# A change to a kernel

A Trainium2 kernel in raw Bass. Each change is traced through the code before it is run; then its result is given, and at the end why.

## The inputs

From the reference program:

~~~python
kernel_name = 'mk_macaron_d1_jaxref_r8_70c780'
~~~

The reference program's inputs, by name, type and shape:

~~~text
L0_attn_x: float32 [4, 1024, 128]
L0_attn_Wq: float32 [128, 128]
L0_attn_bq: float32 [128]
L0_attn_Wk: float32 [128, 128]
L0_attn_bk: float32 [128]
L0_attn_Wv: float32 [128, 128]
L0_attn_bv: float32 [128]
L0_attn_Wp: float32 [128, 128]
L0_attn_bp: float32 [128]
L0_ffn_wqkv: float32 [2, 128, 1536]
L0_ffn_q_scale: float32 [2, 64]
L0_ffn_k_scale: float32 [2, 64]
L0_ffn_wo: float32 [2, 512, 128]
L0_ffn_ln_g: float32 [2, 128]
L0_ffn_ln_b: float32 [2, 128]
L0_ffn_w1: float32 [2, 128, 682]
L0_ffn_b1: float32 [2, 682]
L0_ffn_w2: float32 [2, 341, 128]
L0_ffn_b2: float32 [2, 128]
~~~

## The kernel

This version passes the check below. Parts that the changes do not touch are left out, as marked.

~~~python
from contextlib import ExitStack
import numpy as np
import concourse.bass as bass
from concourse import mybir
FP32 = mybir.dt.float32
BF16 = mybir.dt.bfloat16
ALU = mybir.AluOpType
ACT = mybir.ActivationFunctionType
AX = mybir.AxisListType
P = 128
B, T, C = 4, 1024, 128
NT = T // P
LAYERS = 2
FH, FD, WIN = 8, 64, 64
PAIRS = FH // 2
INNER = FH * FD
HID = int(C * 4 * 2 / 3)
CH = 3
HC = -(-HID // CH)
QK_SCALE = 8.0
H, DH = 16, 8
QUADS = H // 4
PARTS = 3
# ... lines 24 to 32 left out
MROWS = 4 * DH
MASKED = -1e30
def rotary_tables():
    half = np.arange(0, FD, 2, dtype=np.float32)
# ... lines 37 to 42 left out
    scale = (base[None, :].astype(np.float64) ** power[:, None]).astype(np.float32)
    scale = np.concatenate([scale, scale], axis=-1)
    cos, sin = np.cos(freqs), np.sin(freqs)
    sign = np.concatenate([-np.ones(FD // 2), np.ones(FD // 2)]).astype(np.float32)
    out = np.empty((2, T, 2, FD), np.float32)
    out[0, :, 0] = cos * scale * np.float32(QK_SCALE)
    out[1, :, 0] = sin * scale * sign * np.float32(QK_SCALE)
# ... lines 50 to 58 stand in the diff
    c[:, C_CENTRE:C_CENTRE + P] = np.eye(P) - 1.0 / P
    i, j = np.arange(WIN)[:, None], np.arange(WIN)[None]
    causal, back = j <= i, i <= j
    rows = np.empty((2, 2, WIN, P), np.float32)
# ... lines 63 to 72 stand in the diff
        self.used_semaphores = []
def semaphore(nc, m, ctx, name):
    handle = ctx.enter_context(nc.semaphore(name))
# ... lines 76 to 87 left out
class LayerNorm:
    def __init__(self, nc, m, ctx, name, dst):
        self.nc, self.m, self.dst = nc, m, dst
        self.sq, self.log_var, self.rstd = (
            ctx.enter_context(nc.sbuf_tensor(f"{name}_{n}", [P, 2, 512], FP32)) for n in ("sq", "log_var", "rstd"))
# ... lines 93 to 110 left out
    def scalar(self, act):
        nc, m, N = self.nc, self.m, B * T // 512
        nc.scalar.preload_act_table_set("natural_log_exp_and_others")
        for n in range(N + 1):
# ... lines 115 to 119 left out
            if n >= 1:
                k = n - 1
                act.wait_ge(self.varred, k + 1)
                nc.scalar.activation(self.log_var[:, k % 2, :], m.bank[4 + k % 2][:, :], ACT.Ln,
                                     bias=m.eps[:, :]).then_inc(self.logged, 1)
# ... lines 125 to 127 left out
                nc.scalar.activation(self.rstd[:, k % 2, :], self.log_var[:, k % 2, :], ACT.Exp,
                                     scale=-0.5).then_inc(self.rstd_ready, 1)
# ... lines 130 to 148 left out
def setup_phase(nc, m, a, dst, binary, small_in, aw_in):
    ctx = ExitStack()
    with ctx:
        def sb(name, shape, dt=FP32):
            return ctx.enter_context(nc.sbuf_tensor(name, shape, dt))
        def sem(name):
            return semaphore(nc, m, ctx, name)
        x_rows = sb("su_x_rows", [P, B * NT, C])
        consts = sb("su_consts", [P, C_END])
# ... lines 158 to 162 left out
        zeroed = sem("su_zeroed")
# ... lines 164 to 173 left out
        ready = sem("su_ready")
# ... lines 175 to 224 left out
        def _(act):
            for q, name in enumerate(("L0_ffn_q_scale", "L0_ffn_k_scale")):
                rows = a[name].rearrange("(a l) d -> a l d", a=1)
# ... lines 228 to 232 left out
            act.dma_start(base[:, :, :, :, :], a["rot"].rearrange("a p t q d -> p a t q d")).then_inc(t_in, 16)
# ... lines 234 to 236 left out
        @block.vector
        def _(dve):
            dve.wait_ge(c_in, 16)
# ... lines 240 to 248 stand in the diff
            dve.wait_ge(aw_in, 16 * 4)
            nc.vector.tensor_reduce(total[:, :], w[:, :, :], AX.X, ALU.add, apply_absolute_value=True)
            nc.vector.tensor_scalar(positive[:, :, :], w[:, :, :], 0.0, None, ALU.is_gt).then_inc(summed, 1)
# ... lines 252 to 302 left out
def ffn_phase(nc, m, name):
    ctx = ExitStack()
    with ctx:
        def sb(n, shape, dt=FP32):
            return ctx.enter_context(nc.sbuf_tensor(f"{name}_{n}", shape, dt))
        def sem(n):
            return semaphore(nc, m, ctx, f"{name}_{n}")
        hT = sb("hT", [P, B, P])
        rot = [sb(f"rot{b}", [P, 2 * INNER]) for b in range(B)]
        rot2 = [sb(f"rot2{i}", [P, 2 * INNER]) for i in range(2)]
        sq = [sb(f"sq{i}", [P, 2 * INNER]) for i in range(2)]
        ss = sb("ss", [P, B, 2 * FH])
# ... lines 315 to 328 stand in the diff
        x1 = sb("x1", [P, B, P + 1])
        h2 = sb("h2", [P, B, P])
        hn = sb("hn", [P, B * P])
        u = sb("u", [HC, CH, B * P])
        zeroed, ht_staged, x1_zero, x1_before = (
            sem(s) for s in ("zeroed", "ht_staged", "x1_zero", "x1_before"))
# ... lines 335 to 349 stand in the diff
        block = ctx.enter_context(nc.Block())
        qk_pair = m.psum[:, 0:2, :]
        def pair(b):
            return m.psum[:, 2 + 2 * (b % 2):4 + 2 * (b % 2), :]
# ... lines 354 to 357 left out
        class Tile:
# ... lines 359 to 361 left out
            def cur(self, b):
                return self.it * B + (B + b + 1)
            def prev(self, b):
                return self.it * B + (b + 1)
            def now(self):
                return self.it + 2
            def before(self):
                return self.it + 1
            def chunk(self, k):
                return self.it * CH + (k + 1)
            def copied(self, copies=1):
                return self.it * (16 * copies) + 16 * copies
        def tile(it):
            return Tile(it // NT, it % NT, it)
        def turns(engine, turn, before_layer=None):
            turn(None, None, tile(0))
            turn(tile(0), None, tile(1))
            for l in range(LAYERS):
# ... lines 380 to 382 left out
                with engine.Fori(0, NT - 2 if last else NT) as t:
                    def ahead(k):
                        it = t + (l * NT + k)
                        return Tile(l, t + k, it) if last else Tile(it // NT, it % NT, it)
                    turn(ahead(1), Tile(l, t, t + l * NT), ahead(2))
            turn(tile(LAYERS * NT - 1), tile(LAYERS * NT - 2), None)
# ... lines 389 to 399 stand in the diff
                for i in range(2):
                    last = nc.tensor.matmul(qk_pair[:, i, :], hT[:, b, :],
# ... lines 402 to 474 stand in the diff
                                 start=True, stop=True).then_inc(cen_ready, 1)
            def variance(f, n):
                if n:
                    pe.wait_ge(v_evicted, n.cur(B - 1))
                pe.wait_ge(csq_ready, f.now())
# ... lines 480 to 490 left out
            def project_down(f, alone=False):
                for k in range(CH):
                    if alone or k == 0:
                        pe.wait_ge(u_ready, f.chunk(k if alone else CH - 1))
                    last = nc.tensor.matmul(G_BANK[:, :], m.w_all[0:HC, f.l, 512 + 2 * CH * HC + k * P:512 + 2 * CH * HC + (k + 1) * P],
                                            u[:, k, :], start=k == 0, stop=k == CH - 1)
# ... lines 497 to 553 stand in the diff
            for b in range(B):
                act.sem_inc(vmix_done[b], 16)
            def squares(n, b):
                act.wait_ge(qk_ready, n.cur(b))
                act.wait_ge(ss_ready, n.cur(b) - 2)
# ... lines 559 to 565 stand in the diff
                act.wait_ge(vmix_done[b], n.copied())
                nc.scalar.activation(v_cur[b][:, :, 0:FD], V_BANK[:, :].rearrange("p (h d) -> p h d", h=FH),
                                     ACT.Copy).then_inc(v_evicted, 1)
            def norms(n, b):
# ... lines 570 to 587 stand in the diff
            def deviation(f):
                act.wait_ge(var_ready, f.now())
                nc.scalar.activation(hn[:, :], A_BANK[:, :], ACT.Ln, bias=m.eps[:, :]).then_inc(lv_ready, 1)
                act.wait_ge(lv_ready, f.now())
                nc.scalar.activation(hn[:, :], hn[:, :], ACT.Exp, scale=-0.5).then_inc(rstd_ready, 1)
            def gelu(f, k, alone=False):
# ... lines 594 to 659 stand in the diff
            nc.vector.memset(x1[:, :, :], 0.0).then_inc(x1_zero, 1)
            dve.sem_inc(out_done, NT)
            def before_layer(l):
                dve.wait_ge(out_done, l * NT + NT)
                dve.wait_ge(x1_zero, l + 1)
                nc.vector.memset(x1[:, :, P:P + 1], 0.0).then_inc(x1_zero, 1)
# ... lines 666 to 673 stand in the diff
                two = m.tab[:, bass.ds(n.l * (2 * NT) + n.t + NT, 1), :].rearrange("p a (q d) -> p (a q) d", q=2).unsqueeze(2).broadcast_to([P, 2, FH, FD])
                dst = rot2[b % 2][:, :].rearrange("p (q h d) -> p q h d", q=2, h=FH)
                for i in range(2):
                    last = nc.vector.tensor_tensor(dst[:, :, :, 32 * i:32 * i + 32], qk[:, :, :, 32 - 32 * i:64 - 32 * i],
# ... lines 678 to 705 stand in the diff
                out = pair(b)[:, :, 0:4 * (FD + 1)].rearrange("p a (h d) -> p a h d", h=4)
                nc.vector.reciprocal(rden[:, b, :].rearrange("p (a h) -> p a h", a=2), out[:, :, :, FD]).then_inc(rd_ready, 1)
                dve.wait_ge(rd_ready, n.cur(b))
                dve.wait_ge(ot_ready, n.cur(b) - 2)
                nc.vector.tensor_tensor(o[b % 2][:, :].rearrange("p (a h d) -> p a h d", a=2, h=4), out[:, :, :, 0:FD],
                                        rden[:, b, :].rearrange("p (a h) -> p a h", a=2).unsqueeze(3).broadcast_to([P, 2, 4, FD]),
                                        ALU.mult).then_inc(o_ready, 1)
            def add_attention(f):
                x_in = m.xs[:, f.l, :, bass.ds(f.t * P + 1, P)]
                dve.wait_ge(x1_zero, 1)
                dve.wait_ge(out_done, f.it + NT)
                nc.vector.tensor_copy(x1[:, :, 0:1], x1[:, :, P:P + 1]).then_inc(x1_before, 1)
                dve.wait_ge(x1_before, f.it + 1)
                dve.wait_ge(wo_ready, f.now())
                nc.vector.tensor_tensor(x1[:, :, 1:P + 1], G_BANK[:, :].rearrange("p (b t) -> p b t", b=B),
                                        x_in, ALU.add).then_inc(x1_done, 1)
                dve.wait_ge(x1_done, f.now())
                nc.vector.tensor_copy(h2[0:64, :, :], x1[0:64, :, 1:P + 1])
                nc.vector.tensor_copy(h2[64:128, :, :], x1[64:128, :, 0:P]).then_inc(h2_staged, 1)
# ... lines 725 to 732 left out
            def add_gated(f):
# ... lines 734 to 736 left out
                nc.vector.scalar_tensor_tensor(x_out, G_BANK[:, :].rearrange("p (b t) -> p b t", b=B), m.b2_all[:, f.l:f.l + 1],
                                               x1[:, :, 1:P + 1], ALU.add, ALU.add).then_inc(out_done, 1)
                if f.l == LAYERS - 1:
                    x = m.X[:, :].rearrange("p (b t) -> p b t", b=B)[:, :, bass.ds(f.t * P, P)]
                    dve.wait_ge(x1_zero, 1)
                    dve.wait_ge(out_done, f.it + NT + 1)
# ... lines 743 to 865 stand in the diff
        if isinstance(b, int):
            v = scratch[which, b:b + 1, :, :, 4 * j:4 * j + 4, :]
# ... lines 868 to 872 left out
    for i in range(PARTS):
        rows = slice(i * PARTS * DH, (i + 1) * PARTS * DH)
        sp.dma_start(K[rows, :, :].rearrange("p h t -> p (h t)"),
                     quad(1)[i * DH:(i + 1) * DH].unsqueeze(0).broadcast_to([PARTS, DH, 4 * T])).then_inc(done, 16)
def load_max_stacks(sp, scratch, Qm, Km, b, j, done):
    def head(which, h):
# ... lines 879 to 881 left out
    for h in range(4):
        group = slice(32 * h, 32 * h + 32)
        sp.dma_start(Qm[group, :], head(0, h).unsqueeze(0).broadcast_to([2, 2 * DH, T])).then_inc(done, 16)
        for i in range(2):
            half = slice(32 * h + 16 * i, 32 * h + 16 * i + 16)
            sp.dma_start(Km[half, :], head(1, h)[i * DH:(i + 1) * DH].unsqueeze(0).broadcast_to([2, DH, T])).then_inc(done, 16)
def project_phase(nc, m, a, stream, V, Y, Q, K, Qm, Km, scratch, binary):
    N = B * T // 512
    ctx = ExitStack()
    with ctx:
        def sb(n, shape, dt=FP32):
            return ctx.enter_context(nc.sbuf_tensor(f"prj_{n}", shape, dt))
        def sem(n):
            return semaphore(nc, m, ctx, f"prj_{n}")
# ... lines 896 to 899 left out
        def part(u, i):
# ... lines 901 to 906 left out
        qk_ready, part1, rest_ready, part2, part3, v_ready, v_done = (
            sem(s) for s in ("qk_ready", "part1", "rest_ready", "part2", "part3", "v_ready", "v_done"))
        stored = [[sem(f"stored{b}{i}") for i in range(2)] for b in range(B)]
        third_stored = [[sem(f"third_stored{b}{i}") for i in range(2)] for b in range(B)]
        stacks, zeroed = sem("stacks"), sem("zeroed")
# ... lines 912 to 1034 left out
        def sb(n, shape, dt=FP32):
            return ctx.enter_context(nc.sbuf_tensor(f"att_{n}", shape, dt))
        def sem(n):
            return semaphore(nc, m, ctx, f"att_{n}")
        vq = [sb(f"vq{s}", [P, NT, 4, DH + 1]) for s in range(SLOTS)]
        Qm, Km = Qm + [sb("Qm2", [P, T], BF16)], Km + [sb("Km2", [P, T], BF16)]
        probs = [sb(f"probs{r}", [P, 4, 512]) for r in range(2)]
        neg_half = sb("neg_half", [P, SLOTS, 32, 2])
        neg_max = sb("neg_max", [P, 2, 16])
# ... lines 1044 to 1132 left out
            def scores(q, u, e):
                qc, kt = u // NT, u % NT
                pe.wait_ge(e_done, q.pairs(u, e))
                for h in (2 * e, 2 * e + 1):
                    last = nc.tensor.matmul(e_slot(e)[:, h % 2, :], K[q.slot()][:, h, kt * P:(kt + 1) * P],
                                            Q[q.slot()][:, h, qc * 512:(qc + 1) * 512], start=True, stop=True)
                last.then_inc(e_filled, 1)
# ... lines 1140 to 1222 left out
            def stage(q, ahead):
                k = q.n + ahead
                src = V[:, bass.ds(k // QUADS * NT, NT), bass.ds(k % QUADS * 32, 32)].rearrange("p t (h d) -> p t h d", h=4)
                nc.vector.tensor_copy(vq[q.slot(ahead)][:, :, :, 0:DH], src).then_inc(v_staged, 1)
# ... lines 1227 to 1281 left out
        def sem(n):
            return semaphore(nc, m, ctx, f"outp_{n}")
# ... lines 1284 to 1316 left out
def store_phase(nc, m, a):
    ctx = ExitStack()
    with ctx:
        rows = ctx.enter_context(nc.sbuf_tensor("st_rows", [P, B * NT, C], FP32))
# ... lines 1321 to 1344 left out
def build(nc, a):
    ctx = ExitStack()
    with ctx:
        m = Memory()
        def sb(name, shape, dt=FP32):
            return ctx.enter_context(nc.sbuf_tensor(name, shape, dt))
# ... lines 1351 to 1359 left out
        m.tab = sb("tab", [P, LAYERS * 2 * NT, 2 * FD])
        m.ident = sb("ident", [P, P])
        m.centre = sb("centre", [P, P])
# ... lines 1363 to 1371 stand in the diff
            return m.xs[:, 0, n // 2, 1 + (n % 2) * 512:1 + (n % 2 + 1) * 512]
        small_in, aw_in = (ctx.enter_context(nc.semaphore(name)) for name in ("small_in", "aw_in"))
# ... lines 1374 to 1377 left out
        with ExitStack() as branch:
            m.att_w, m.att_bias, m.bv_row, V, Y = (
                branch.enter_context(nc.sbuf_tensor(name, shape, FP32)) for name, shape in (
# ... lines 1381 to 1414 left out
~~~

## The check

Each version is built for the chip and then run in the instruction-level simulator with its race detector on. The run must end, and the outputs must be finite and agree with the reference within bounds. A version can fail by a data race, a semaphore race, a deadlock, NaN or inf, wrong values, a read of memory that it has not written, or a refusal by the build. The simulator fills memory that was never written with NaN and refuses most reads of bytes that still belong to an earlier tile.

## Change 1, to the kernel above

~~~diff
--- before.py
+++ after.py
@@ -50,9 +50,8 @@
     out[0, :, 1] = cos / scale
     out[1, :, 1] = sin / scale * sign
     return np.ascontiguousarray(out.reshape(2, NT, P, 2, FD).transpose(0, 2, 1, 3, 4))
-C_ID, C_CENTRE, C_MASK_Q = 0, P, 2 * P
-C_MASK_K = C_MASK_Q + 4 * P
-C_END = C_MASK_K + 2 * WIN
+C_ID, C_CENTRE, C_MASK = 0, P, 2 * P
+C_END = C_MASK + 2 * P
 def constants():
     c = np.zeros((P, C_END), np.float32)
     c[:, C_ID:C_ID + P] = np.eye(P)
@@ -63,10 +62,7 @@
     for later in range(2):
         rows[later, 0] = np.concatenate([np.where(back & bool(later), 0, MASKED), np.where(causal, 0, MASKED)], axis=1)
         rows[later, 1] = np.concatenate([np.where(back, 0, MASKED), np.where(causal, 0, MASKED)], axis=1)
-    for head in range(2):
-        c[head * WIN:(head + 1) * WIN, C_MASK_Q:C_MASK_K] = rows.transpose(2, 0, 1, 3).reshape(WIN, 4 * P)
-    for k, mask in enumerate((rows[0, 0], rows[1, 0])):
-        c[:, C_MASK_K + k * WIN:C_MASK_K + (k + 1) * WIN] = mask.T
+    c[:, C_MASK:] = rows.reshape(2, P, P).transpose(1, 0, 2).reshape(P, 2 * P)
     return c
 class Memory:
     def __init__(self):
@@ -240,9 +236,7 @@
             nc.vector.tensor_copy(m.ident[:, :], consts[:, C_ID:C_ID + P])
             nc.vector.tensor_copy(m.centre[:, :], consts[:, C_CENTRE:C_CENTRE + P])
             nc.vector.tensor_copy(m.ident_b[:, :], consts[:, C_ID:C_ID + P])
-            nc.vector.memset(m.ones_b[:, :], 1.0)
-            nc.vector.tensor_copy(m.mask_q[:, :, :], consts[:, C_MASK_Q:C_MASK_K].rearrange("p (a n) -> p a n", a=2))
-            nc.vector.tensor_copy(m.mask_k[:, :, :], consts[:, C_MASK_K:C_MASK_K + 2 * WIN].rearrange("p (a n) -> p a n", a=2)).then_inc(ready, 1)
+            nc.vector.tensor_copy(m.mask[:, :, :], consts[:, C_MASK:].rearrange("p (a n) -> p a n", a=2)).then_inc(ready, 1)
             for n in range(B * NT // 4):
                 dve.wait_ge(x_tr, n + 1)
                 nc.vector.tensor_copy(m.X[:, n * 512:(n + 1) * 512], m.bank[n % 4][:, :]).then_inc(x_ev, 1)
@@ -315,14 +309,13 @@
         ssc = sb("ssc", [P, B, 2 * FH])
         log_ss = sb("log_ss", [P, B, 2 * FH])
         rnorm = sb("rnorm", [P, B, 2 * FH])
-        q_pad = [sb(f"q_pad{b}", [P, PAIRS, 2, 2, WIN]) for b in range(B)]
-        k_blk = [sb(f"k_blk{b}", [P, PAIRS, 3, WIN]) for b in range(B)]
-        q_rnd = [sb(f"q_rnd{i}", [P, PAIRS, 2, 2, WIN], BF16) for i in range(2)]
-        k_rnd = [sb(f"k_rnd{i}", [P, PAIRS, 3, WIN], BF16) for i in range(2)]
+        tiny = sb("tiny", [P, 2 * FH])
+        qkT = [sb(f"qkT{b}", [P, 2, PAIRS, 3 * WIN]) for b in range(B)]
+        neg_max = sb("neg_max", [P, B, FH])
+        shift = sb("shift", [P, B, FH])
+        probsT = [sb(f"probsT{i}", [P, FH, P]) for i in range(2)]
         v_cur = [sb(f"v_cur{b}", [P, FH, FD + 1]) for b in range(B)]
         v_mix = [sb(f"v_mix{b}", [P, FH, FD + 1]) for b in range(B)]
-        neg_max = sb("neg_max", [P, B, PAIRS * 2])
-        diag = [sb(f"diag{i}", [P, 2, PAIRS, P], BF16) for i in range(2)]
         rden = sb("rden", [P, B, FH])
         o = [sb(f"o{i}", [P, INNER]) for i in range(2)]
         oT = sb("oT", [P, 4, B, P])
@@ -335,15 +328,15 @@
         kprev_done, vprev_done, vmix_done = ([sem(f"{s}{b}") for b in range(B)]
                                              for s in ("kprev_done", "vprev_done", "vmix_done"))
         per_b = ("qk_ready", "v_ready", "sq_ready", "ss_ready", "ssc_ready", "rn_log", "rn_ready",
-                 "rot_done", "add_done", "qkn_ready", "tr_ready", "qk_evicted", "rounded",
-                 "v_evicted", "s_ready", "max_ready", "d_ready", "st_ready", "p_ready",
-                 "pv_ready", "rd_ready", "o_ready", "ot_ready", "ot_evicted")
+                 "rot_done", "add_done", "k_ready", "tr_ready", "qk_evicted", "v_evicted", "s_ready",
+                 "max_ready", "shift_ready", "p_ready", "pt_ready", "pt_evicted", "pv_ready", "rd_ready",
+                 "o_ready", "ot_ready", "ot_evicted")
+        (qk_ready, v_ready, sq_ready, ss_ready, ssc_ready, rn_log, rn_ready,
+         rot_done, add_done, k_ready, tr_ready, qk_evicted, v_evicted, s_ready,
+         max_ready, shift_ready, p_ready, pt_ready, pt_evicted, pv_ready, rd_ready,
+         o_ready, ot_ready, ot_evicted) = [sem(s) for s in per_b]
         per_it = ("wo_ready", "x1_done", "h2_staged", "cen_ready", "csq_ready", "var_ready",
                   "lv_ready", "rstd_ready", "hn_ready", "w2_ready", "out_done")
-        (qk_ready, v_ready, sq_ready, ss_ready, ssc_ready, rn_log, rn_ready,
-         rot_done, add_done, qkn_ready, tr_ready, qk_evicted, rounded,
-         v_evicted, s_ready, max_ready, d_ready, st_ready, p_ready,
-         pv_ready, rd_ready, o_ready, ot_ready, ot_evicted) = [sem(s) for s in per_b]
         (wo_ready, x1_done, h2_staged, cen_ready, csq_ready, var_ready,
          lv_ready, rstd_ready, hn_ready, w2_ready, out_done) = [sem(s) for s in per_it]
         a_ready, g_ready, gelu_done, u_ready = sem("a_ready"), sem("g_ready"), sem("gelu_done"), sem("u_ready")
@@ -389,11 +382,11 @@
             turn(None, tile(LAYERS * NT - 1), None)
         @block.tensor
         def _(pe):
-            for s in (qk_ready, v_ready, tr_ready, s_ready, st_ready, pv_ready, ot_ready):
+            for s in (qk_ready, v_ready, tr_ready, s_ready, pt_ready, pv_ready, ot_ready):
                 pe.sem_inc(s, B)
             for s in (wo_ready, cen_ready, var_ready, w2_ready):
                 pe.sem_inc(s, 1)
-            def project(n, b, f=None):
+            def project_qk(n, b):
                 pe.wait_ge(ht_staged, n.copied(2))
                 pe.wait_ge(rot_done, n.cur(b) - 1)
                 pe.wait_ge(sq_ready, n.cur(b) - 1)
@@ -402,73 +395,67 @@
                                             m.wqkv[:, bass.ds(n.l, 1), i * INNER:(i + 1) * INNER].rearrange("p a n -> p (a n)"),
                                             start=True, stop=True)
                 last.then_inc(qk_ready, 1)
-                if b:
-                    pe.wait_ge(v_evicted, n.cur(b) - 1)
-                elif f:
-                    pe.wait_ge(u_ready, f.chunk(CH - 1))
+            def project_v(n, b):
+                pe.wait_ge(v_evicted, n.cur(b) - 1)
                 nc.tensor.matmul(V_BANK[:, :], hT[:, b, :],
                                  m.wqkv[:, bass.ds(n.l, 1), 2 * INNER:3 * INNER].rearrange("p a n -> p (a n)"),
                                  start=True, stop=True).then_inc(v_ready, 1)
             def turn_qk(n, b):
-                pe.wait_ge(qkn_ready, n.cur(b))
+                pe.wait_ge(k_ready, n.cur(b))
                 pe.wait_ge(ot_evicted, n.cur(b) - 2)
                 for i in range(8):
                     last = nc.tensor.transpose(pair(b)[:, i // 4, (i % 4) * P:(i % 4 + 1) * P],
                                                rot[b][:, i * P:(i + 1) * P], m.ident[:, :])
                 last.then_inc(tr_ready, 1)
             def scores(n, b):
-                pe.wait_ge(rounded, n.cur(b))
-                for i in range(2):
-                    nc.tensor.matmul(pair(b)[:, i, :].rearrange("p (j n) -> p j n", j=2), m.ident_b[:, :],
-                                     m.mask_q[:, bass.ds(n.later, 1), :].broadcast_to([P, 2, 2 * P]),
+                pe.wait_ge(qk_evicted, n.cur(b))
+                for h2 in range(2):
+                    nc.tensor.matmul(pair(b)[:, h2, :].rearrange("p (j n) -> p j n", j=PAIRS), m.ident_b[:, :],
+                                     m.mask[:, bass.ds(n.later, 1), :].broadcast_to([P, PAIRS, P]),
                                      start=True, stop=False, skip_group_check=True)
                 for j in range(PAIRS):
-                    for w in range(2):
-                        o_ = (j % 2 * 2 + w) * P
-                        last = nc.tensor.matmul(
-                            pair(b)[:, j // 2, o_:o_ + P], q_rnd[b % 2][:, j, w, :, :].rearrange("p h i -> p (h i)"),
-                            k_rnd[b % 2][:, j, w:w + 2, :].rearrange("p a j -> p (a j)"),
-                            start=False, stop=True, skip_group_check=True)
+                    for h2 in range(2):
+                        for w in range(2):
+                            half = slice(FD * h2, FD * h2 + FD)
+                            last = nc.tensor.matmul(
+                                pair(b)[WIN * w:WIN * (w + 1), h2, j * P:(j + 1) * P],
+                                qkT[b][half, 0, j, WIN * (w + 1):WIN * (w + 2)],
+                                qkT[b][half, 1, j, WIN * w:WIN * (w + 2)],
+                                start=False, stop=True, skip_group_check=True)
                 last.then_inc(s_ready, 1)
-            def scores_turned(n, b):
-                pe.wait_ge(d_ready, n.cur(b))
-                for w in range(2):
-                    mask = m.mask_k[:, bass.ds(n.later, 1), :] if w == 0 else m.mask_k[:, 1:2, :]
-                    nc.tensor.matmul(pair(b)[:, w, :].rearrange("p (h i) -> p h i", h=FH), m.ident_b[:, :],
-                                     mask.broadcast_to([P, FH, WIN]),
-                                     start=True, stop=False, skip_group_check=True)
-                    nc.tensor.matmul(pair(b)[:, w, :], m.ones_b[:, :], diag[b % 2][:, w, :, :].rearrange("p j i -> p (j i)"),
-                                     start=False, stop=False, skip_group_check=True)
-                    for j in range(PAIRS):
-                        last = nc.tensor.matmul(
-                            pair(b)[:, w, j * P:(j + 1) * P], k_blk[b][:, j, w:w + 2, :].rearrange("p a j -> p (a j)"),
-                            q_pad[b][:, j, w, :, :].rearrange("p h i -> p (h i)"),
-                            start=False, stop=True, skip_group_check=True)
-                last.then_inc(st_ready, 1)
+            def turn_probs(n, b):
+                pe.wait_ge(p_ready, n.cur(b))
+                for h in range(FH):
+                    last = nc.tensor.transpose(pair(b)[:, h // 4, (h % 4) * P:(h % 4 + 1) * P],
+                                               rot[b][:, h * P:(h + 1) * P], m.ident[:, :])
+                last.then_inc(pt_ready, 1)
             def outputs(n, b):
-                pe.wait_ge(p_ready, n.cur(b))
+                pe.wait_ge(pt_evicted, n.cur(b))
                 pe.wait_ge(v_evicted, n.cur(b))
                 pe.wait_ge(vmix_done[b], n.copied() + 16)
                 pe.wait_ge(vprev_done[b], n.copied())
-                probs = rot[b][:, :].rearrange("p (w h i) -> p w h i", w=2, h=FH)
                 for h in range(FH):
                     for w in range(2):
                         last = nc.tensor.matmul(
                             pair(b)[WIN * w:WIN * (w + 1), h // 4, (h % 4) * (FD + 1):(h % 4 + 1) * (FD + 1)],
-                            probs[:, w, h, :], (v_cur if w else v_mix)[b][:, h, :], start=True, stop=True)
+                            probsT[b % 2][:, h, WIN * w:WIN * (w + 1)], (v_cur if w else v_mix)[b][:, h, :],
+                            start=True, stop=True)
                 last.then_inc(pv_ready, 1)
             def turn_outputs(n, b):
                 pe.wait_ge(o_ready, n.cur(b))
                 for i in range(4):
                     last = nc.tensor.transpose(pair(b)[:, 0, i * P:(i + 1) * P], o[b % 2][:, i * P:(i + 1) * P], m.ident[:, :])
                 last.then_inc(ot_ready, 1)
-            def project_out(f):
-                pe.wait_ge(ot_evicted, f.cur(B - 1))
-                pe.wait_ge(out_done, f.it + NT)
-                for k in range(4):
+            def project_out(f, part):
+                if part == 0:
+                    pe.wait_ge(ot_evicted, f.cur(B - 1))
+                    pe.wait_ge(out_done, f.it + NT)
+                for k in (2 * part, 2 * part + 1):
                     last = nc.tensor.matmul(G_BANK[:, :], m.w_all[:, f.l, k * P:(k + 1) * P],
-                                            oT[:, k, :, :].rearrange("p b t -> p (b t)"), start=k == 0, stop=k == 3)
-                last.then_inc(wo_ready, 1)
+                                            oT[:, k, :, :].rearrange("p b t -> p (b t)"), start=k == 0, stop=k == 3,
+                                            skip_group_check=True)
+                if part == 1:
+                    last.then_inc(wo_ready, 1)
             def centre(f):
                 pe.wait_ge(h2_staged, f.now())
                 nc.tensor.matmul(G_BANK[:, :], m.centre[:, :], h2[:, :, :].rearrange("p b t -> p (b t)"),
@@ -497,57 +484,78 @@
                 last.then_inc(w2_ready, 1)
             def turn(n, f, x):
                 if n:
-                    turn_qk(n, 0)
+                    project_qk(n, 3)
                     turn_qk(n, 1)
-                    project(n, 2)
-                if f:
-                    project_out(f)
-                if n:
-                    scores(n, 0)
+                    turn_probs(n, 0)
+                if f:
+                    project_out(f, 0)
+                if n:
                     scores(n, 1)
+                    outputs(n, 0)
+                    project_v(n, 3)
+                if f:
+                    project_out(f, 1)
+                if n:
+                    turn_outputs(n, 0)
+                if x:
+                    project_qk(x, 0)
+                if n:
+                    turn_qk(n, 2)
                 if f:
                     centre(f)
                 if n:
-                    project(n, 3)
-                    scores_turned(n, 0)
+                    turn_probs(n, 1)
+                    scores(n, 2)
                 if f:
                     variance(f, n)
                 if n:
-                    scores_turned(n, 1)
-                    outputs(n, 0)
-                if f:
+                    outputs(n, 1)
+                if x:
+                    if f:
+                        pe.wait_ge(lv_ready, f.now())
+                    project_v(x, 0)
+                if n:
+                    turn_outputs(n, 1)
+                if f:
+                    if x:
+                        pe.wait_ge(v_evicted, x.cur(0))
                     gated(f, 0, n is None)
-                if n:
-                    outputs(n, 1)
-                    turn_outputs(n, 0)
+                if x:
+                    project_qk(x, 1)
+                if n:
+                    turn_qk(n, 3)
+                    turn_probs(n, 2)
+                    scores(n, 3)
                 if f:
                     gated(f, 1, n is None)
                 if n:
-                    turn_outputs(n, 1)
-                    turn_qk(n, 2)
-                    turn_qk(n, 3)
+                    outputs(n, 2)
                 if f:
                     gated(f, 2, n is None)
-                if x:
-                    project(x, 0, f)
-                if n:
-                    scores(n, 2)
-                    scores(n, 3)
+                if n:
+                    turn_outputs(n, 2)
+                if x:
+                    project_qk(x, 2)
+                    if f:
+                        pe.wait_ge(u_ready, f.chunk(CH - 1))
+                    project_v(x, 1)
+                    turn_qk(x, 0)
                 if f:
                     project_down(f, n is None)
-                if x:
-                    project(x, 1)
-                if n:
-                    scores_turned(n, 2)
-                    scores_turned(n, 3)
-                    outputs(n, 2)
+                if n:
+                    turn_probs(n, 3)
+                if x:
+                    scores(x, 0)
+                if n:
                     outputs(n, 3)
-                    turn_outputs(n, 2)
+                if x:
+                    project_v(x, 2)
+                if n:
                     turn_outputs(n, 3)
             turns(pe, turn)
         @block.scalar
         def _(act):
-            for s in (sq_ready, v_evicted, rn_log, rn_ready, qk_evicted, p_ready, ot_evicted):
+            for s in (sq_ready, v_evicted, rn_log, rn_ready, qk_evicted, p_ready, pt_evicted, ot_evicted):
                 act.sem_inc(s, B)
             for s in (csq_ready, lv_ready, rstd_ready):
                 act.sem_inc(s, 1)
@@ -559,7 +567,7 @@
                 nc.scalar.activation(sq[b % 2][:, :], qk_pair, ACT.Square).then_inc(sq_ready, 1)
             def values(n, b):
                 if isinstance(n.it, int):
-                    act.wait_ge(zeroed, 1)
+                    act.wait_ge(zeroed, 2)
                 act.wait_ge(v_ready, n.cur(b))
                 act.wait_ge(pv_ready, n.prev(b))
                 act.wait_ge(vprev_done[b], n.copied())
@@ -570,18 +578,33 @@
                 act.wait_ge(ssc_ready, n.cur(b))
                 nc.scalar.activation(log_ss[:, b, :], ssc[:, b, :], ACT.Ln).then_inc(rn_log, 1)
                 act.wait_ge(rn_log, n.cur(b))
-                act.wait_ge(qkn_ready, n.prev(b))
+                act.wait_ge(k_ready, n.prev(b))
+                act.wait_ge(p_ready, n.prev(b))
                 nc.scalar.activation(rnorm[:, b, :], log_ss[:, b, :], ACT.Exp, scale=-0.5).then_inc(rn_ready, 1)
             def evict_qk(n, b):
                 if isinstance(n.it, int):
-                    act.wait_ge(zeroed, 2)
+                    act.wait_ge(zeroed, 1)
                 act.wait_ge(tr_ready, n.cur(b))
-                act.wait_ge(st_ready, n.prev(b))
+                act.wait_ge(s_ready, n.prev(b))
                 act.wait_ge(kprev_done[b], n.copied())
-                nc.scalar.activation(k_blk[b][:, :, 1:3, :], pair(b)[:, 1, :].rearrange("p (j w i) -> p j w i", j=PAIRS, w=2), ACT.Copy)
-                qt = pair(b)[:, 0, :].rearrange("p (j w i) -> p j w i", j=PAIRS, w=2)
-                nc.scalar.activation(q_pad[b][0:64, :, :, 0, :], qt[0:64], ACT.Copy)
-                nc.scalar.activation(q_pad[b][64:128, :, :, 1, :], qt[64:128], ACT.Copy).then_inc(qk_evicted, 1)
+                nc.scalar.activation(qkT[b][:, :, :, WIN:3 * WIN], pair(b).rearrange("p q (j i) -> p q j i", j=PAIRS),
+                                     ACT.Copy).then_inc(qk_evicted, 1)
+            def exponentials(n, b):
+                act.wait_ge(shift_ready, n.cur(b))
+                for h in range(FH):
+                    last = nc.scalar.activation(rot[b][:, h * P:(h + 1) * P], pair(b)[:, h % 2, (h // 2) * P:(h // 2 + 1) * P],
+                                                ACT.Exp, bias=shift[:, b, h:h + 1], scale=rnorm[:, b, h:h + 1])
+                last.then_inc(p_ready, 1)
+            def evict_probs(n, b):
+                act.wait_ge(pt_ready, n.cur(b))
+                act.wait_ge(pv_ready, n.cur(b) - 2)
+                nc.scalar.activation(probsT[b % 2][:, :, :].rearrange("p h t -> p (h t)"),
+                                     pair(b).rearrange("p a n -> p (a n)"), ACT.Copy).then_inc(pt_evicted, 1)
+            def evict_outputs(n, b):
+                act.wait_ge(ot_ready, n.cur(b))
+                act.wait_ge(wo_ready, n.before())
+                nc.scalar.activation(oT[:, :, b, :], pair(b)[:, 0, :].rearrange("p (k t) -> p k t", k=4),
+                                     ACT.Copy).then_inc(ot_evicted, 1)
             def square_centred(f):
                 act.wait_ge(cen_ready, f.now())
                 nc.scalar.activation(hn[:, :], G_BANK[:, :], ACT.Square).then_inc(csq_ready, 1)
@@ -594,66 +617,69 @@
                 act.wait_ge(g_ready, f.chunk(k))
                 nc.scalar.activation(u[:, k, :], ag_banks(k, alone)[1][0:HC, :], ACT.Gelu,
                                      bias=m.b1_all[:, f.l, CH + k:CH + k + 1]).then_inc(gelu_done, 1)
-            def exponentials(n, b):
-                act.wait_ge(st_ready, n.cur(b))
-                nc.scalar.activation(rot[b][:, :].rearrange("p (w n) -> p w n", w=2), pair(b), ACT.Exp).then_inc(p_ready, 1)
-            def evict_outputs(n, b):
-                act.wait_ge(ot_ready, n.cur(b))
-                act.wait_ge(wo_ready, n.before())
-                nc.scalar.activation(oT[:, :, b, :], pair(b)[:, 0, :].rearrange("p (k t) -> p k t", k=4),
-                                     ACT.Copy).then_inc(ot_evicted, 1)
             def turn(n, f, x):
                 if not n:
                     nc.scalar.preload_act_table_set("natural_log_exp_and_others")
                 if n:
-                    evict_qk(n, 0)
+                    squares(n, 3)
                     evict_qk(n, 1)
-                    squares(n, 2)
-                    values(n, 2)
-                    norms(n, 2)
+                    evict_probs(n, 0)
+                    exponentials(n, 1)
+                    values(n, 3)
+                    norms(n, 3)
+                    evict_outputs(n, 0)
+                if x:
+                    squares(x, 0)
+                if n:
+                    evict_qk(n, 2)
                 if f:
                     square_centred(f)
                 if n:
-                    squares(n, 3)
-                    values(n, 3)
-                    exponentials(n, 0)
+                    evict_probs(n, 1)
                 if f:
                     deviation(f)
                 if n:
-                    norms(n, 3)
-                    exponentials(n, 1)
-                if f:
-                    gelu(f, 0, n is None)
-                if n:
-                    evict_outputs(n, 0)
-                if f:
-                    gelu(f, 1, n is None)
-                if n:
-                    evict_outputs(n, 1)
-                    evict_qk(n, 2)
-                    evict_qk(n, 3)
-                if f:
-                    gelu(f, 2, n is None)
-                    if n:
-                        nc.scalar.preload_act_table_set("natural_log_exp_and_others")
-                if x:
-                    squares(x, 0)
+                    exponentials(n, 2)
+                if x:
                     values(x, 0)
                     norms(x, 0)
+                if n:
+                    evict_outputs(n, 1)
+                if f:
+                    gelu(f, 0, n is None)
+                if x:
                     squares(x, 1)
+                if n:
+                    evict_qk(n, 3)
+                    evict_probs(n, 2)
+                if f:
+                    gelu(f, 1, n is None)
+                    gelu(f, 2, n is None)
+                if n:
+                    evict_outputs(n, 2)
+                if f and n:
+                    nc.scalar.preload_act_table_set("natural_log_exp_and_others")
+                if x:
+                    norms(x, 1)
+                if n:
+                    exponentials(n, 3)
+                if x:
                     values(x, 1)
-                if n:
-                    exponentials(n, 2)
-                if x:
-                    norms(x, 1)
-                if n:
-                    exponentials(n, 3)
-                    evict_outputs(n, 2)
+                    evict_qk(x, 0)
+                    squares(x, 2)
+                if n:
+                    evict_probs(n, 3)
+                if x:
+                    exponentials(x, 0)
+                    values(x, 2)
+                if n:
                     evict_outputs(n, 3)
+                if x:
+                    norms(x, 2)
             turns(act, turn)
         @block.vector
         def _(dve):
-            for s in (ss_ready, ssc_ready, rot_done, qkn_ready, rounded, max_ready, rd_ready, o_ready):
+            for s in (ss_ready, rot_done, max_ready, rd_ready, o_ready):
                 dve.sem_inc(s, B)
             for s in (x1_done, h2_staged, hn_ready):
                 dve.sem_inc(s, 1)
@@ -666,8 +692,8 @@
                 dve.wait_ge(x1_zero, l + 2)
             def rotate(n, b):
                 qk = qk_pair.rearrange("p q (h d) -> p q h d", h=FH)
-                dve.wait_ge(sq_ready, n.cur(b))
-                dve.wait_ge(pv_ready, n.prev(b))
+                dve.wait_ge(qk_ready, n.cur(b))
+                dve.wait_ge(pt_ready, n.prev(b))
                 one = m.tab[:, bass.ds(n.l * (2 * NT) + n.t, 1), :].rearrange("p a (q d) -> p (a q) d", q=2).unsqueeze(2).broadcast_to([P, 2, FH, FD])
                 nc.vector.tensor_tensor(rot[b][:, :].rearrange("p (q h d) -> p q h d", q=2, h=FH), qk, one, ALU.mult)
                 dve.wait_ge(add_done, n.cur(b) - 2)
@@ -678,28 +704,15 @@
                                                    two[:, :, :, 32 * i:32 * i + 32], ALU.mult)
                 last.then_inc(rot_done, 1)
             def sums(n, b):
+                dve.wait_ge(sq_ready, n.cur(b))
+                dve.wait_ge(ssc_ready, n.prev(b))
                 nc.vector.tensor_reduce(ss[:, b, :], sq[b % 2][:, :].rearrange("p (h d) -> p h d", d=FD),
                                         AX.X, ALU.add).then_inc(ss_ready, 1)
-                dve.wait_ge(ss_ready, n.cur(b))
-                dve.wait_ge(rn_log, n.prev(b))
-                nc.vector.tensor_scalar(ssc[:, b, :], ss[:, b, :], 1e-24, None, ALU.max).then_inc(ssc_ready, 1)
-            def normalise(n, b):
-                dve.wait_ge(add_done, n.cur(b))
-                dve.wait_ge(rn_ready, n.cur(b))
-                r = rot[b][:, :].rearrange("p (h d) -> p h d", d=FD)
-                nc.vector.tensor_tensor(r, r, rnorm[:, b, :].unsqueeze(2).broadcast_to([P, 2 * FH, FD]),
-                                        ALU.mult).then_inc(qkn_ready, 1)
-            def round_qk(n, b):
-                dve.wait_ge(qk_evicted, n.cur(b))
-                dve.wait_ge(s_ready, n.cur(b) - 2)
-                nc.vector.tensor_copy(q_rnd[b % 2][:, :, :, :, :].rearrange("p j w h i -> p (j w h i)"),
-                                      q_pad[b][:, :, :, :, :].rearrange("p j w h i -> p (j w h i)"))
-                dve.wait_ge(kprev_done[b], n.copied())
-                nc.vector.tensor_copy(k_rnd[b % 2][:, :, :, :].rearrange("p j a i -> p (j a i)"),
-                                      k_blk[b][:, :, :, :].rearrange("p j a i -> p (j a i)")).then_inc(rounded, 1)
             def maximum(n, b):
                 dve.wait_ge(s_ready, n.cur(b))
-                nc.vector.tensor_reduce(neg_max[:, b, :], pair(b).rearrange("p a (h j) -> p (a h) j", h=4),
+                dve.wait_ge(shift_ready, n.prev(b))
+                nc.vector.tensor_reduce(neg_max[:, b, :].rearrange("p (j a) -> p a j", a=2),
+                                        pair(b).rearrange("p a (j n) -> p a j n", j=PAIRS),
                                         AX.X, ALU.max, negate=True).then_inc(max_ready, 1)
             def divide(n, b):
                 dve.wait_ge(pv_ready, n.cur(b))
@@ -743,123 +756,140 @@
                     nc.vector.scalar_tensor_tensor(x, x_out, 0.5, x, ALU.mult, ALU.add)
             def turn(n, f, x):
                 if n:
-                    round_qk(n, 0)
-                    round_qk(n, 1)
-                    rotate(n, 2)
-                if f:
-                    add_attention(f)
-                if n:
-                    maximum(n, 0)
-                    sums(n, 2)
-                    maximum(n, 1)
-                    normalise(n, 2)
                     rotate(n, 3)
                     sums(n, 3)
+                    maximum(n, 1)
+                    divide(n, 0)
+                if f:
+                    add_attention(f)
+                if x:
+                    rotate(x, 0)
+                    sums(x, 0)
+                if n:
+                    maximum(n, 2)
+                    divide(n, 1)
                 if f:
                     scale_centred(f)
-                if n:
-                    normalise(n, 3)
-                    divide(n, 0)
+                if x:
+                    rotate(x, 1)
                 if f:
                     gate(f, 0, n is None)
-                if n:
-                    divide(n, 1)
+                if x:
+                    sums(x, 1)
+                if n:
+                    maximum(n, 3)
                 if f:
                     gate(f, 1, n is None)
                 if n:
-                    round_qk(n, 2)
+                    divide(n, 2)
                 if f:
                     gate(f, 2, n is None)
-                if n:
-                    round_qk(n, 3)
-                if x:
-                    rotate(x, 0)
-                if n:
-                    maximum(n, 2)
-                if x:
-                    sums(x, 0)
-                if n:
-                    maximum(n, 3)
-                if x:
-                    normalise(x, 0)
+                if x:
+                    rotate(x, 2)
+                    sums(x, 2)
                 if f:
                     add_gated(f)
                 if x:
-                    rotate(x, 1)
-                    sums(x, 1)
-                    normalise(x, 1)
-                if n:
-                    divide(n, 2)
+                    maximum(x, 0)
+                if n:
                     divide(n, 3)
             turns(dve, turn, before_layer)
         @block.gpsimd
         def _(pool):
-            for s in (add_done, d_ready):
+            for s in (add_done, ssc_ready, k_ready, shift_ready):
                 pool.sem_inc(s, B)
             for b in range(B):
-                nc.gpsimd.memset(k_blk[b][:, :, 2, :], 0.0)
+                last = nc.gpsimd.memset(qkT[b][:, 1, :, 2 * WIN:3 * WIN], 0.0)
+            last.then_inc(zeroed, 1)
+            nc.gpsimd.memset(tiny[:, :], 1e-24)
+            for b in range(B):
                 last = nc.gpsimd.memset(v_cur[b][:, :, :], 1.0)
             last.then_inc(zeroed, 1)
-            for b in range(B):
-                last = nc.gpsimd.memset(q_pad[b][:, :, :, :, :], 0.0)
-            last.then_inc(zeroed, 1)
+            pool.wait_ge(zeroed, 2)
             def add(n, b):
                 pool.wait_ge(rot_done, n.cur(b))
                 nc.gpsimd.tensor_tensor(rot[b][:, :], rot[b][:, :], rot2[b % 2][:, :], ALU.add).then_inc(add_done, 1)
-            def spread(n, b):
+            def clip(n, b):
+                pool.wait_ge(ss_ready, n.cur(b))
+                pool.wait_ge(rn_log, n.prev(b))
+                nc.gpsimd.tensor_tensor(ssc[:, b, :], ss[:, b, :], tiny[:, :], ALU.max).then_inc(ssc_ready, 1)
+            def normalise_keys(n, b):
+                pool.wait_ge(rn_ready, n.cur(b))
+                pool.wait_ge(add_done, n.cur(b))
+                k = rot[b][:, INNER:].rearrange("p (h d) -> p h d", d=FD)
+                nc.gpsimd.tensor_tensor(k, k, rnorm[:, b, FH:].unsqueeze(2).broadcast_to([P, FH, FD]),
+                                        ALU.mult).then_inc(k_ready, 1)
+            def scale_maximum(n, b):
                 pool.wait_ge(max_ready, n.cur(b))
-                nc.gpsimd.tensor_tensor(diag[b % 2][:, :, :, :],
-                                        neg_max[:, b, :].rearrange("p (j w) -> p w j", w=2).unsqueeze(3).broadcast_to([P, 2, PAIRS, P]),
-                                        m.ident[:, :].unsqueeze(1).unsqueeze(1).broadcast_to([P, 2, PAIRS, P]),
-                                        ALU.mult).then_inc(d_ready, 1)
+                pool.wait_ge(p_ready, n.prev(b))
+                nc.gpsimd.tensor_tensor(shift[:, b, :], neg_max[:, b, :], rnorm[:, b, 0:FH], ALU.mult).then_inc(shift_ready, 1)
             def turn(n, f, x):
                 if n:
-                    add(n, 2)
-                    spread(n, 0)
-                    spread(n, 1)
+                    normalise_keys(n, 2)
                     add(n, 3)
+                    clip(n, 3)
+                    scale_maximum(n, 1)
+                if n:
+                    normalise_keys(n, 3)
                 if x:
                     add(x, 0)
-                if n:
-                    spread(n, 2)
-                    spread(n, 3)
-                if x:
+                    clip(x, 0)
+                if n:
+                    scale_maximum(n, 2)
+                if x:
+                    normalise_keys(x, 0)
                     add(x, 1)
+                    clip(x, 1)
+                if n:
+                    scale_maximum(n, 3)
+                if x:
+                    normalise_keys(x, 1)
+                    add(x, 2)
+                    clip(x, 2)
+                    scale_maximum(x, 0)
             turns(pool, turn)
         @block.sync
         def _(sp):
             def stage(n):
                 if not isinstance(n.it, int):
                     sp.lower_val(n.it + 1)
-                    sp.wait_ge(zeroed, 1)
+                    sp.wait_ge(zeroed, 2)
                 sp.wait_ge(v_ready, n.prev(B - 1))
                 sp.wait_ge(out_done, n.it + 1)
                 for half in range(2):
                     rows = slice(64 * half, 64 * half + 64)
                     sp.dma_start(hT[rows, :, :], m.xs[rows, bass.ds(n.l, 1), :, bass.ds(n.t * P + (1 - half), P)]
                                  .rearrange("p a b t -> p (a b) t")).then_inc(ht_staged, 16)
-            def keep(n, b):
+            def keep_keys(n, b):
                 if isinstance(n.it, int):
-                    sp.wait_ge(zeroed, 1)
-                sp.wait_ge(st_ready, n.prev(b))
-                sp.dma_start(k_blk[b][:, :, 0, :], k_blk[b][:, :, 2, :]).then_inc(kprev_done[b], 16)
+                    sp.wait_ge(zeroed, 2)
+                sp.wait_ge(s_ready, n.prev(b))
+                sp.dma_start(qkT[b][:, 1, :, 0:WIN], qkT[b][:, 1, :, 2 * WIN:3 * WIN]).then_inc(kprev_done[b], 16)
+            def keep_values(n, b):
                 sp.wait_ge(pv_ready, n.prev(b))
                 sp.dma_start(v_mix[b][0:64, :, :], v_cur[b][64:128, :, :]).then_inc(vprev_done[b], 16)
             def mix(n, b):
                 sp.wait_ge(v_evicted, n.cur(b))
                 sp.dma_start(v_mix[b][64:128, :, :], v_cur[b][0:64, :, :]).then_inc(vmix_done[b], 16)
             def turn(n, f, x):
-                if n:
-                    mix(n, 2)
+                if x:
+                    stage(x)
+                if n:
                     mix(n, 3)
                 if x:
-                    stage(x)
-                    keep(x, 0)
-                    keep(x, 1)
+                    keep_keys(x, 0)
+                    keep_values(x, 0)
                     mix(x, 0)
+                if x:
+                    keep_keys(x, 1)
+                    keep_values(x, 1)
+                if x:
+                    keep_keys(x, 2)
+                    keep_values(x, 2)
                     mix(x, 1)
-                    keep(x, 2)
-                    keep(x, 3)
+                    mix(x, 2)
+                    keep_keys(x, 3)
+                    keep_values(x, 3)
             turns(sp, turn)
 def load_stacks(sp, scratch, Q, K, b, j, done):
     def quad(which):
@@ -1363,9 +1393,7 @@
         m.mean_ones = sb("mean_ones", [P, P])
         m.eps = sb("eps", [P, 1])
         m.ident_b = sb("ident_b", [P, P], BF16)
-        m.ones_b = sb("ones_b", [P, P], BF16)
-        m.mask_q = sb("mask_q", [P, 2, 2 * P], BF16)
-        m.mask_k = sb("mask_k", [P, 2, WIN], BF16)
+        m.mask = sb("mask", [P, 2, P], BF16)
         binary = nc.dram_tensor("binary_weights", (P, 4, C), FP32, kind="Internal").ap()
         scratch = nc.dram_tensor("qk_parts", (2, B, PARTS, DH, H, T), BF16, kind="Internal").ap()
         def stream(n):
~~~

### Trace

**Step 1. The hunks in order.**
- Constants: `C_MASK_Q`/`C_MASK_K` become one `C_MASK` block of 2·P columns. `m.mask` [P,2,P] bf16 replaces `mask_q`, `mask_k` and `ones_b`.
- FFN buffers: `q_pad`, `k_blk`, `q_rnd`, `k_rnd` and `diag` go. `tiny`, `qkT`, `shift` and `probsT` come.
- Semaphores: `qkn_ready`, `rounded`, `d_ready` and `st_ready` go. `k_ready`, `shift_ready`, `pt_ready` and `pt_evicted` come.
- PE: `project` splits in two, `scores` uses fp32 64×64 tiles, `turn_probs` replaces `scores_turned`, and `project_out` is halved.
- ACT: new `evict_qk`, `exponentials` and `evict_probs`; `turn` reordered.
- DVE: `rotate` waits `qk_ready` instead of `sq_ready`; `sums` takes the `sq_ready` wait; `normalise` and `round_qk` go.
- Pool: `clip`, `normalise_keys` and `scale_maximum`. SP: `keep` splits into keys and values.

**Step 2. Mask and score layout.** `rows` is (later, w, i, key), so `reshape(2, P, P).transpose(1, 0, 2)` puts the query w·64+i on the partition. `scores` writes `pair(b)[WIN*w:WIN*(w+1), h2, ...]`, the same rows. Queries come from columns 64(w+1) onward and keys from 64w to 64w+128, that is previous then current. Head 2j+h2 sits on partitions 64·h2 of chunk j. `neg_max` uses "(j a) -> a j", and `exponentials` uses `h % 2` and `h // 2`. All agree.

**Step 3. Accumulation and row tiles.** The start=True mask matmul covers all 512 columns and 128 partitions of bank h2, so every has_written bit is set before the start=False products add. Do two row tiles share a bank? The row half is 64·h2 and the bank is h2, so each row tile owns its bank. The halves of `project_out` keep G_BANK open across products that write V_BANK and the pairs. The waits around `project_v` (`lv_ready`, then `v_evicted` before `gated`) show V_BANK sharing with A_BANK rather than with G_BANK. The accumulation survives.

**Step 4. Initial counts.** There are 24 names in `per_b`. PE seeds 7, ACT 8, DVE 5 and Pool 4, which sums to 24, each by its own incrementing engine. For it=0, b=0, `cur` is 5 and `prev` is 1, below the seed of 4. Each engine issues every stage in order n3,x0,x1,x2 or n1,n2,n3,x0 or 0..3, so counts match b.

**Step 5. First contents.** The `qkT` key columns 128:192 are zeroed before `zeroed`=1. `keep_keys` of tile 0 waits `zeroed`≥2 and copies them to 0:64. Query columns 0:64 are never read. `tiny` is set before the memset that raises `zeroed` to 2, and Pool itself waits on 2. `keep_values` follows that SP wait, so `v_cur` is set.

**Step 6. Reuse of `rot[b]`, `qkT`, `rnorm`.** `rotate(x,b)` waits `pt_ready` of n,b, the last reader of the probabilities. `exponentials` overwrites `rot[b]` after `shift_ready`, which follows max, scores, `qk_evicted` and `tr_ready`, so the transposes have read it. `evict_qk` waits `s_ready` prev and `kprev_done`, and `scores` inherits the DMA order through `qk_evicted`. `rnorm` is rewritten after `k_ready` and `p_ready` of the previous trip, and both Pool uses come before those. `probsT` and `o` wait at `cur(b) - 2`. Pairs 0/2 and 1/3 share banks, and `turn_qk` waits `ot_evicted` at cur−2. No overlap is left here.

**Step 7. Deadlock, middle trip.** PE `gated(f,0)` waits `v_evicted` x0, which needs `project_v(x,0)`, earlier on PE, and `lv_ready`, earlier on ACT. `project_v(x,1)` waits on u chunk 2; DVE `gate(f,2)` sits after `divide(n,2)`, which needs `outputs(n,2)`, already issued. `turn_qk(x,0)` needs `k_ready` x0, from Pool after `norms(x,0)`, which needs `shift_ready` n2, earlier on Pool. `evict_probs(n,3)` precedes `exponentials(x,0)`, as PE's `turn_probs(n,3)` precedes `scores(x,0)`. SP `mix(x,1)` waits late, but `keep_*` of x,2 is before it. First trip: all prev waits are met by seeds. In the last trips x is None and the x waits vanish. No cycle shows.

**Step 8. Space and operands.** Removed per partition from the FFN buffers: 16384+12288+4096+3072+4096+128 = 40064 bytes. Added there: 64+24576+128+128+8192 = 33088. Space shrinks. Pool's new operands are all SBUF, and each DVE instruction has at most one PSUM input. `evict_qk` maps [P,2,4,128] to the same shape.

**Step 9. The removed wait in `rotate`.** Before: `dve.wait_ge(sq_ready, n.cur(b))`, so DVE read banks 0 and 1 only after ACT's Square had finished. Now: `dve.wait_ge(qk_ready, n.cur(b))`. ACT's `squares` waits that same `qk_ready` and `ss_ready` cur−2, then reads `qk_pair`. For tile 0, b=0, both wait for `qk_ready` ≥ 5. DVE's other waits are `pt_ready` ≥ 1 and `add_done` ≥ 3, met by seeds, and ACT's `ss_ready` ≥ 3 is met too. The same matmul's increment releases both engines onto the same banks, all partitions.

Does any line order them? `sq_ready` now enters DVE only in `sums`, after `rotate`, and ACT waits on no `rot_done`. Nothing orders them, in tile 0 or on later trips. The PE side is closed, since `project_qk` waits both `rot_done` and `sq_ready`.

**Step 10. Is a read beside a read a fault?** The data is not changed by either. But the Trainium skill's PSUM page says that two different engines on one bank × quadrant at once raise PSUM_COLLISION, and it names a ScalarE read with a VectorE read as measured, with wrong data read. So this is a bank conflict by the chip's rule. Whether the race detector reports a pair of reads is not shown in the code.

**Step 11. Weighing.** Layout, counts, reuse, space and progress close. The single opening is `squares` against `rotate` on banks 0 and 1, met at the first projected tile because one semaphore releases both. The forecast is a PSUM bank conflict there, with a pass as the alternative if pairs of reads are tolerated.

Verdict before the run: it fails with a data race (chance of passing: 45 in 100).

### Result

The version was refused by the build.

~~~text
AssertionError: tensor_tensor on nc.gpsimd: max with in0 dt.float32, in1 dt.float32 and out dt.float32 has no Pool-engine datapath: with a floating-point out the Pool engine runs only pow, or add, subtract and mult on floating-point inputs (neuron-cc: NCC_IBIR766 "the Pool engine only supports pow/add/subtract/mult for float TensorTensor", or NCC_IXCG966 / NCC_IXCG083 when in0 is a 32- or 64-bit integer); use nc.vector.tensor_tensor
  line 850, in _: turns(pool, turn)
  line 370, in turns: turn(None, None, tile(0))
  line 836, in turn: clip(x, 0)
  line 815, in clip: nc.gpsimd.tensor_tensor(ssc[:, b, :], ss[:, b, :], tiny[:, :], ALU.max).then_inc(ssc_ready, 1)
~~~

## Trying a fix

The build stops at `clip(x, 0)` in the first turn of the Pool block. The message says that `nc.gpsimd.tensor_tensor` with `max` on fp32 inputs and an fp32 output has no Pool-engine datapath; it allows pow, or add, subtract and mult. Change 1 set this off by moving the floor of `ssc` from the vector engine's `tensor_scalar(..., 1e-24, None, ALU.max)` to Pool, with `tiny` as second operand. The trace checked only that Pool's operands lie in SBUF. A repair that keeps the floor on Pool has to keep the logarithm's input positive with an operation that Pool has. `ss` is a sum of squares, so it is never negative, and adding `tiny` supplies that floor. Changing the operation keeps the work on Pool and leaves every semaphore as it is. The other printed Pool `tensor_tensor` calls, in `add`, `normalise_keys` and `scale_maximum`, use add or mult.

~~~diff
--- before.py
+++ after.py
@@ -813,5 +813,5 @@
                 pool.wait_ge(ss_ready, n.cur(b))
                 pool.wait_ge(rn_log, n.prev(b))
-                nc.gpsimd.tensor_tensor(ssc[:, b, :], ss[:, b, :], tiny[:, :], ALU.max).then_inc(ssc_ready, 1)
+                nc.gpsimd.tensor_tensor(ssc[:, b, :], ss[:, b, :], tiny[:, :], ALU.add).then_inc(ssc_ready, 1)
             def normalise_keys(n, b):
                 pool.wait_ge(rn_ready, n.cur(b))
~~~

Add is among the operations that the message allows. A zero sum still becomes 1e-24, and for an ordinary sum the addend vanishes in fp32 rounding, so the values should agree. No count, wait or space changes. The remaining risk is a fault that the refusal hid: `squares` and `rotate` still read banks 0 and 1 unordered, as Step 9 found, and the check may report that pair. A pass is somewhat more likely than not. Chance of passing: 66 in 100.

The patched version failed with a data race.

~~~text
PsumBankConflict: PSUM bank conflict (core 0): DVE READ(psum) and the earlier Activation READ(psum) both use PSUM bank 0, partitions 0-31, and nothing orders them: the earlier instruction is Activation instruction #32 and engine DVE is only synchronized with Activation instructions through #31. Two engines may not access one 2048-byte PSUM bank within the same 32-partition quadrant at the same time, reads included and whether or not their bytes overlap (here partitions 0-127 on Activation and 0-127 on DVE): the bank is one single-ported RAM per partition and the hardware does not arbitrate. On trn2 the NEFF runs to completion and NRT reports TRAINIUM_NC_ERROR_TYPE_PSUM_COLLISION (NRT_EXEC_COMPLETED_WITH_ERR, code 1004), a colliding read can return corrupted data and a colliding Activation or DVE write is mostly dropped; measured for every pairing of a PE write, an Activation read or write and a DVE read or write in one block, clean across quadrants and across banks. Order the two with a semaphore wait, or put them on different banks. (neuron-cc's scheduler fences such pairs, in a pas
~~~

### A second try, on top of the first

The first fault is gone: the build accepts the Pool add. The run now shows the fault that the refusal hid, which Step 9 of the trace had found. In the message, whose end is cut, DVE's read of PSUM bank 0 is unordered against Activation instruction #32, also a read; DVE is synchronized with Activation only through #31. These are `rotate` and `squares`, both reading `qk_pair`, banks 0 and 1, over partitions 0-127. Change 1 made `rotate` wait for `qk_ready`, the same increment that releases `squares`, and moved the `sq_ready` wait into `sums`, after the read. A repair has to order the pair. Waiting for `sq_ready` in `rotate` does so and implies `qk_ready`, since the Square follows that wait on ACT. The opposite order would need a new `rot_done` wait on ACT. The later wait in `sums` may stay.

~~~diff
--- before.py
+++ after.py
@@ -693,5 +693,5 @@
             def rotate(n, b):
                 qk = qk_pair.rearrange("p q (h d) -> p q h d", h=FH)
-                dve.wait_ge(qk_ready, n.cur(b))
+                dve.wait_ge(sq_ready, n.cur(b))
                 dve.wait_ge(pt_ready, n.prev(b))
                 one = m.tab[:, bass.ds(n.l * (2 * NT) + n.t, 1), :].rearrange("p a (q d) -> p (a q) d", q=2).unsqueeze(2).broadcast_to([P, 2, FH, FD])
~~~

Every `rotate` now follows its `squares`, and `project_qk` already waits for both before it rewrites the banks. The new edge could close a cycle only if `squares` needed a later DVE step. Before `squares(x, 1)` ACT runs `gelu(f, 0)`, whose printed wait needs `g_ready`, not `gate(f, 0)`; the other tiles showed no cycle either. Seeds are unchanged. Another hidden conflict, likely in the left-out bank definitions, is the remaining risk. Chance of passing: 80 in 100.

The patched version passed the check.

The final run confirms both edits together: `clip` builds with add, the read conflict on `qk_pair` is gone and the outputs stay within bounds; the patched version was not run on a chip. The patch cures both faults. It gives up starting `rotate` on `qk_ready` beside the Square, and `tiny` is now added rather than used as a floor. ACT waiting on `rot_done` in `squares` is another place to order the reads, untried.

## Why change 1 failed

The rule that decides the refusal comes from the message: with a floating-point output, Pool's `tensor_tensor` has only a short list of operations, and max is not among them. `ss`, `ssc` and `tiny` are float32 by the default of `sb`. Before the change the floor was a vector instruction with one tensor input and an immediate, so the rule did not reach it.

The second rule concerns PSUM: two engines may not access one bank within one 32-partition quadrant at the same time, even when both only read. Before the change, the wait on `sq_ready` in `rotate` kept the two reads apart.

On a chip. The build refuses this version, so no program exists and nothing reaches a chip.

The trace in hindsight. Step 8 was incomplete. It closed Pool's operands with "Pool's new operands are all SBUF", checking memory but never the operation or dtype. No step examined `clip`'s `ALU.max` as an instruction form; step 1 only listed `clip`. The printed lines showed float32 operands, and a vector `tensor_scalar` turned into a two-tensor Pool instruction. That move should have raised the question.

Steps 9 to 11 put a bank conflict first, yet a refusal at build precedes any run. Step 11's "single opening" was false, since `clip` was another. The conflict itself was real: once `clip` built, the race detector reported it, which also answers the question that step 10 left open. The patched version does not have it, since `rotate` again waits for `sq_ready`.

Step 4's 24 seeds and step 8's 40064 and 33088 bytes recount correctly. Step 4's list of orders is incomplete: Pool's `normalise_keys` runs n2,n3,x0,x1. That order still keeps its counts in step with b, so the conclusion stands.

To carry over. When a change gives the Pool engine a `tensor_tensor` with a floating-point output, check its ALU operation against pow, add, subtract and mult, besides checking that its operands are in SBUF. When a change leaves two engines' reads of one PSUM bank, within the same 32-partition quadrant, with nothing to order them, treat the pair as a conflict although neither writes.
